# A change to a kernel

A Trainium2 kernel in raw Bass. Each change is traced through the code before it is run; then its result is given, and at the end why.

## The inputs

From the reference program:

~~~python
kernel_name = 'mk_gnn_preln_d1_gnn_r16_673c24'
~~~

The reference program's inputs, by name, type and shape:

~~~text
x: float32 [1024, 512]
src: int32 [16384]
dst: int32 [16384]
L0_gnn_cond: float32 [16, 256, 512]
L0_gnn_bn_w: float32 [512]
L0_gnn_bn_b: float32 [512]
L0_gnn_gcn_in_w: float32 [512, 512]
L0_gnn_gcn_in_b: float32 [512]
L0_gnn_gcn_out_w: float32 [512, 512]
L0_gnn_gcn_out_b: float32 [512]
L0_gnn_Wq: float32 [4, 512, 512]
L0_gnn_Wk: float32 [4, 512, 512]
L0_gnn_Wv: float32 [4, 512, 512]
L0_gnn_Wo: float32 [4, 512, 512]
L0_gnn_ln2_w: float32 [4, 512]
L0_gnn_ln2_b: float32 [4, 512]
L0_gnn_ln3_w: float32 [4, 512]
L0_gnn_ln3_b: float32 [4, 512]
L0_gnn_geglu_w: float32 [4, 512, 4096]
L0_gnn_geglu_b: float32 [4, 4096]
L0_gnn_ffo_w: float32 [4, 2048, 512]
L0_gnn_ffo_b: float32 [4, 512]
~~~

## The kernel

This version passes the check below. Parts that the changes do not touch are left out, as marked.

~~~python
import concourse.bass as bass
from concourse import mybir
from contextlib import ExitStack
def gnn_preln_kernel(
    nc: bass.Bass,
    x: bass.AP,
    src: bass.AP,
    dst: bass.AP,
    condT: bass.AP,
    pieces: bass.AP,
    cols: bass.AP,
    rows: bass.AP,
    out: bass.AP,
):
    f32 = mybir.dt.float32
    f32r = mybir.dt.float32r
    f16 = mybir.dt.float16
    i32 = mybir.dt.int32
    i16 = mybir.dt.int16
    ALU = mybir.AluOpType
    ACT = mybir.ActivationFunctionType
    AX = mybir.AxisListType
    P = 128
    N, D = x.shape
    NT, KC = N // P, D // P
    GROUPS = condT.shape[0]
    M = condT.shape[3] // 2
    PAIRS = 4
    E = src.shape[0] * src.shape[1]
    CHUNKS = E // P
    HALF = N // 2
    L = (pieces.shape[0] - 10) // 32
    UNITS = GROUPS * PAIRS
    MG = 8
    PIECES = 4 * MG
    FIRST_PIECES = 10
    SETS = 2 * (MG - 1)
    A11, A12, A22, S1, S2, S3, S4 = range(7)
    A21 = S1
    DOWN_PIECE = [2, 6, 10, 14, 18, 22, 25, 28]
    AHEAD_PIECE = [5, 9, 13, 17, 21, 29, 30, 31]
    LOADS = (PIECES - SETS) // 2
    SET_PIECES = [DOWN_PIECE[q] + 1 + c for q in range(MG - 1) for c in range(2)]
    FIRST_ORDER = (0, 1, 2, 3, 8, 9, 4, 5, 6, 7)
    COL = {"bn_w": 0, "bn_b": 4, "ln2_w": 8, "ln2_b": 24, "ln3_w": 40, "ln3_b": 56, "geglu_b": 72}
    EPS = 1e-5
    FLUSHES = 3
    FLUSH = (CHUNKS + NT - 1) // FLUSHES
    SLOTS = CHUNKS + NT
    RING = 8
    HEAVY, PICKS = 1024.0, 32
    G_FIRST, G_STEP = 15, 14
# ... lines 53 to 59 stand in the diff
    ROUND = 1.5 * 2.0 ** 23
    FAR = 2.0 ** 14
    DECODE_AT = 11
    Q_SCALE = 0.125
    assert NT == GROUPS and L * 32 == 128 and FLUSH * FLUSHES == CHUNKS + NT - 1 and CHUNKS == P
    assert MID_LOW == MID_HIGH and FAR > 2 * DIGIT and FAR * (2 * P) < 2.0 ** 24
    assert (E + N) * (1 + 2.0 ** -8) < HEAVY * (PICKS - 1)
    assert P * SHIFT * MINUS == -(MID_LOW + DIGIT * MID_HIGH) and FLUSH * P + 1 <= 2 * MID_LOW + 1
    assert (FLUSH * P + 1) * DIGIT - DIGIT * MID_HIGH - MID_LOW < 2.0 ** 24 and MID_LOW + DIGIT * MID_HIGH < 2.0 ** 24
    with ExitStack() as ctx:
        def sb(name, shape, dt, where=ctx):
            return where.enter_context(nc.sbuf_tensor(name, shape, dt))
        def sem(name):
            return ctx.enter_context(nc.semaphore(name))
        stage = sb("stage", [P, 2, 1024], f32)
        o_full = sb("o_full", [P, PAIRS, P], f32)
        full = sb("full", [P, 2, D], f32)
        bias_row = sb("bias_row", [P, D], f32)
        cols_sb = sb("cols_sb", [P, cols.shape[1]], f32)
        ident = sb("ident", [P, P], f32)
        mhalf = sb("mhalf", [P, NT], f32)
        exp_table = sb("exp_table", [P, 1], f32)
        digit_c = sb("digit_c", [P, 1], f32)
        stats = sb("stats", [P, 2, 6], f32)
        mv = sb("mv", [P, 2], f32)
        veps = sb("veps", [P, 1], f32)
        rstd = sb("rstd", [P, 1], f32)
        nmx = sb("nmx", [P, 2], f32)
        rsum = sb("rsum", [P, 2], f32)
        rinv = sb("rinv", [P, 2], f32)
        deg = sb("deg", [P, NT], f32)
        dinv = sb("dinv", [P, NT], f32)
        bn = sb("bn", [P, 8], f32)
        x_stats = sb("x_stats", [P, NT, 6], f32)
        x_mv = sb("x_mv", [P, NT, 2], f32)
        x_veps = sb("x_veps", [P, NT], f32)
        x_rstd = sb("x_rstd", [P, NT], f32)
        index = sb("index", [P, 1], f32)
        need = sb("need", [P, 1], f32)
        rows_sum = sb("rows_sum", [P, NT], f32)
        heavy = sb("heavy", [P, NT], f16)
        seat = sb("seat", [P, NT], f32)
        seats = sb("seats", [P, PICKS], f32)
        steps = sb("steps", [P, 32], f32)
        stairs = sb("stairs", [P, 33], f32)
        x_nm = sb("x_nm", [P, NT], f32)
        first_c = sb("first_c", [P, 1], f32)
        start_c = sb("start_c", [P, NT], f32)
        def overlay(*uses):
            made = []
            for use in uses:
                with ExitStack() as where:
                    made.append([sb(*one, where) for one in use])
            big = max(sum(size(one) for one in use) for use in uses)
            ctx.enter_context(nc.sbuf_tensor(f"room_of_{uses[0][0][0]}", [P, big], mybir.dt.int8))
            return made
        def size(one):
            n = 2 if one[2] in (f16, i16) else 4
            for d in one[1][1:]:
                n *= d
            return n
        (oT_hi, oT_lo), (z2_b, z2_c), (sums_s,) = overlay(
            [("oT_hi", [P, PAIRS, P], f32r), ("oT_lo", [P, PAIRS, P], f32r)],
            [("z2_b", [P, D], f32), ("z2_c", [P, D], f32)],
            [("sums_s", [P, 4, 256], f32)])
        (h,), (oh_s, oh_d, iota0, iota1, shift, minus, before, ones16, ind, ge, per_col, need_row), (_, raw0) = overlay(
            [("h", [P, NT, D], f32)],
            [("oh_s", [P, RING, P], f16), ("oh_d", [P, RING, HALF], f16), ("iota0", [P, SLOTS + 1], f16),
             ("iota1", [P, HALF], f16), ("shift", [P, HALF], f16), ("minus", [P, P], f16),
             ("before", [P, P], f16), ("ones16", [P, P], f16), ("ind", [P, NT, P], f16),
             ("ge", [P, SLOTS], f16), ("per_col", [P, NT], f16), ("need_row", [P, P], f16)],
            [("over_h", [P, 2, 1024], f32), ("raw0", [P, 2, 1024], f32)])
        (w_hi,), (_, dig_h, xs_a) = overlay(
            [("w_hi", [P, 4, KC, D], f32r)],
            [("over_wq_hi", [P, KC, D], f32), ("dig_h", [P, NT, HALF], f32), ("xs_a", [P, NT // 2, D], f32)])
        (w_lo,), (_, dig_l, xs_b) = overlay(
            [("w_lo", [P, 4, KC, D], f32r)],
            [("over_wq_lo", [P, KC, D], f32), ("dig_l", [P, NT, HALF], f32), ("xs_b", [P, NT // 2, D], f32)])
        (at_hi,), (far,), cond, xT3 = overlay(
            [("at_hi", [P, NT, N], f32r)],
# ... lines 140 to 201 left out
        def batches(f):
            made = [batch_of(j) for j in range(FLUSH * f, FLUSH * (f + 1)) if coded_by_scalar(j)]
            return [b for n, b in enumerate(made) if n == 0 or b != made[n - 1]]
# ... lines 205 to 208 left out
        def stair_by_vector(c):
            return c > G_FIRST and (c - G_FIRST) % G_STEP == 0
# ... lines 211 to 228 left out
        ps = ctx.enter_context(nc.psum_tensor("ps", [P, 8, 512], f32))
# ... lines 230 to 266 left out
        g_mm, xs_hi_ok, xs_lo_ok, agg_mm, gcn_ok = (
            sem("g_mm"), sem("xs_hi_ok"), sem("xs_lo_ok"), sem("agg_mm"), sem("gcn_ok"))
# ... lines 269 to 348 left out
        def _(sp):
# ... lines 350 to 440 left out
            for half, buf in enumerate((xs_a, xs_b)):
# ... lines 442 to 622 left out
        def _(act):
# ... lines 624 to 702 left out
            for t in range(NT):
                end = G_DONE[t] + 10 if t < NT - 1 else CHUNKS
# ... lines 705 to 1033 left out
        def _(dve):
            dve.sem_inc(o_part_ok, 2)
            dve.sem_inc(h_att, 1)
            def norm_stats(k, parts):
                for n, part in enumerate(parts):
# ... lines 1039 to 1122 left out
                dve.wait_ge(bn_ok, 2)
                dve.tensor_tensor(sh, cols_sb[:, COL["bn_b"]:COL["bn_b"] + KC], sh, ALU.subtract).then_inc(bn_ok, 1)
            def scatter(c):
                if c >= RING:
                    dve.wait_ge(oh_used, c - RING + 1)
                if stair_by_vector(c):
                    dve.tensor_scalar(oh_d[:, c % RING, 0:SLOTS + 1], iota0[:, :], chunk[:, c:c + 1], 2.0,
                                      ALU.is_lt, ALU.mult)
                dve.tensor_scalar(oh_d[:, c % RING, 2 * P:4 * P].bitcast(f32), lane_of, lane[:, c:c + 1],
                                  pay_word[:, c:c + 1], ALU.is_equal, ALU.mult).then_inc(oh_ok, 1)
            def cond_low(n, slot, part, raw):
                wait_apart(dve, c_hi, 2 * n + part + 1)
                place = slice(2 * part, 2 * part + 2)
                dve.tensor_tensor(cond_lo[slot][:, place, :].rearrange("p k n -> p (k n)"), raw[:, part, :],
                                  bits(cond_hi[slot][:, place, :].rearrange("p k n -> p (k n)")), ALU.subtract)\
                    .then_inc(c_lo, 1)
            def xs_low(t):
                dve.wait_ge(xs_hi_ok, t + 1)
                dve.scalar_tensor_tensor(xs_lo[:, t, :], ps[:, 4 + t % 4, :], dinv[:, t:t + 1], bits(xs_hi[:, t, :]),
                                         ALU.mult, ALU.subtract).then_inc(xs_lo_ok, 1)
            def first_w_low(n):
                dve.wait_ge(w_hi_ok, n + 1)
                which = max(FIRST_ORDER[n] - 2, 0) // 2
                dve.tensor_tensor(attn_place(1, which, n % 2), stage[:, n % 2, :], bits(attn_place(0, which, n % 2)),
                                  ALU.subtract).then_inc(w_ok, 1)
            def low_equal():
                dve.wait_ge(d_low_ok, 2)
                dve.tensor_scalar(d_low[:, :, :], d_low[:, :, :], 0.0, None, ALU.is_equal).then_inc(d_oh_ok, 1)
            def y_of(k):
                dve.wait_ge(bn_ok, 3)
                dve.tensor_scalar(y_place(k), x0T[:, k, :], bn[:, k:k + 1], bn[:, KC + k:KC + k + 1], ALU.mult, ALU.add)\
                    .then_inc(bnf_ok, 1)
            def y_low(k):
                if k < 2:
                    dve.wait_ge(bnf_ok, k + 1)
                else:
                    dve.wait_ge(y_far, k - 1)
                dve.wait_ge(y_hi, k + 1)
                dve.tensor_tensor(yT_lo[:, k, :], y_place(k), bits(yT_hi[:, k, :]), ALU.subtract).then_inc(y_lo, 1)
            def scatters(first, end):
                for c in range(first, end):
                    scatter(c)
            batch_stats(0)
            low_equal()
            batch_stats(1)
            dve.wait_ge(pay_ok, 3)
            dve.wait_ge(pos_ok, 5)
            scatters(0, 8)
            batch_scale()
            for k in range(2):
                y_of(k)
            scatters(8, 10)
            y_low(0)
            dve.wait_ge(deg_mm, 1)
            dve.tensor_copy(stairs_of, ps[:, 2, 0:P]).then_inc(fold_ok, 1)
            y_low(1)
            dve.wait_ge(w_ok, 1)
            first_w_low(1)
            scatters(10, 13)
            y_low(2)
            dve.wait_ge(deg_mm, 2)
            dve.tensor_scalar(stairs[0:32, 0:32], ps[0:32, 2, P:P + 32], 0.5, None, ALU.mult).then_inc(stairs_ok, 1)
            dve.tensor_scalar(stairs[0:32, 32:33], ps[0:32, 2, P:P + 1], -0.25, None, ALU.mult).then_inc(stairs_ok, 1)
            dve.wait_ge(stairs_ok, 2)
            dve.tensor_scalar(stairs[0:32, 0:APART_BY_VECTOR], stairs[0:32, 0:APART_BY_VECTOR], stairs[0:32, 32:33], None,
                              ALU.add).then_inc(stairs_ok, 1)
            dve.wait_ge(stairs_ok, 3)
            for q in range(4):
                last = dve.scalar_tensor_tensor(deg[32 * q:32 * q + 32, :], stairs[0:32, q:32:4], 1.0,
                                                stairs[0:32, q + 1:33:4], ALU.add, ALU.subtract)
            last.then_inc(deg_ok, 1)
            scatters(13, G_FIRST + 1)
            y_low(3)
            for c in range(G_FIRST + 1, CHUNKS):
                scatter(c)
                if c == 40:
                    strips()
                    dve.tensor_scalar(ge[0:NT, :], iota0[0:NT, 0:SLOTS], first_c[0:NT, 0:1], None, ALU.is_ge)\
                        .then_inc(ge_ok, 1)
                if c == 64:
                    dve.wait_ge(ge_mm, 1)
                    dve.tensor_scalar(bank_i[0:1, :], ps[0:1, 3, 0:SLOTS], float(HALF), -float(HALF),
                                      ALU.mult, ALU.add).then_inc(bank_ok, 1)
                if c - 12 in G_DONE:
                    xs_low(G_DONE.index(c - 12))
            to, of, w, upper = (srt[:, n, :] for n in range(4))
            to_1 = pay[:, :, :].rearrange("p a c -> p (a c)")[:, 0:SLOTS]
            dve.wait_ge(oh_used, CHUNKS)
            dve.tensor_copy(to, ps[:, 0, 0:SLOTS]).then_inc(srt_ok, 1)
            dve.tensor_copy(of, ps[:, 1, 0:SLOTS]).then_inc(srt_ok, 1)
            dve.wait_ge(srt_ok, 2)
            dve.tensor_tensor(to_1, ps[:, 0, 1:SLOTS + 1], to, ALU.subtract).then_inc(srt_ok, 1)
            dve.tensor_tensor(of, ps[:, 1, 1:SLOTS + 1], of, ALU.subtract).then_inc(srt_ok, 1)
            dve.wait_ge(srt_ok, 4)
            dve.tensor_scalar(upper, to_1, HALF + 1.0, None, ALU.is_ge).then_inc(srt_ok, 1)
            dve.tensor_scalar(w, to_1, 1.0, None, ALU.is_ge).then_inc(srt_ok, 1)
            dve.tensor_scalar(minus_of, of, -FAR, DIGIT, ALU.mult, ALU.add).then_inc(srt_ok, 1)
            dve.wait_ge(srt_ok, 6)
            dve.scalar_tensor_tensor(to, upper, -float(HALF), to_1, ALU.mult, ALU.add).then_inc(srt_ok, 1)
            dve.scalar_tensor_tensor(w, upper, DIGIT - 1.0, w, ALU.mult, ALU.add).then_inc(srt_ok, 1)
            dve.wait_ge(srt_ok, 9)
            dve.tensor_tensor(minus_of, minus_of, w, ALU.subtract).then_inc(srt_ok, 1)
            def one_hots(j):
                n, slot = CHUNKS + j, j % RING
                s_place, d_place = ring_of(j)
                if j >= 2 * RING:
                    dve.wait_ge(oh_used, n - 2 * RING + 1)
                if not coded_by_scalar(j):
                    dve.tensor_scalar(s_place[:, slot, :], iota0[:, 0:P], of[:, j:j + 1], w[:, j:j + 1],
                                      ALU.is_equal, ALU.mult)
                dve.tensor_scalar(d_place[:, slot, :], iota1[:, :], to[:, j:j + 1], None, ALU.is_equal)\
                    .then_inc(oh_ok, 1)
            def take_low(f, t):
                dve.wait_ge(a_digit, NT * f + t + 1)
                dve.scalar_tensor_tensor(low_of(f, t), high_of(f, t), -DIGIT, ps[:, t, :],
                                         ALU.mult, ALU.add).then_inc(a_low, 1)
            def add_middle(t):
                dve.wait_ge(a_low, NT + t + 1)
                dve.tensor_tensor(both_of(0, t), both_of(0, t), both_of(1, t), ALU.add).then_inc(a_acc, 1)
            def at_low(t):
                dve.wait_ge(a_hi, t + 1)
                dve.scalar_tensor_tensor(at_lo[:, t, :], at16[:, t, :], FLUSHES * MID_LOW,
                                         bits(at_hi[:, t, :]), ALU.add, ALU.subtract).then_inc(a_lo, 1)
            def add_last(t):
                dve.wait_ge(a_acc, t + 1)
                dve.wait_ge(a_low, NT * FLUSHES - NT + t + 1)
                dve.tensor_tensor(at16[:, t, :], both_of(2, t), both_of(0, t), ALU.add).then_inc(a_dec, 1)
            for j in range(FLUSH * FLUSHES):
                one_hots(j)
                if j == 1:
                    xs_low(NT - 1)
                if j >= FLUSH and j % FLUSH == DECODE_AT:
                    for t in range(NT):
                        take_low(j // FLUSH - 1, t)
                    if j // FLUSH == 2:
                        for t in range(NT):
                            add_middle(t)
            def pick_rows():
                dve.wait_ge(seat_ok, 1)
                dve.wait_ge(iota_ok, 4)
                dve.tensor_tensor(pick[0][:, :, :], seats[:, :].unsqueeze(1).broadcast_to([P, NT, PICKS]),
                                  seat[:, :].unsqueeze(2).broadcast_to([P, NT, PICKS]), ALU.is_equal)\
                    .then_inc(pick_ok, 1)
            def take_picked(use, n):
                dve.wait_ge(pick_mm, 3 * use + n + 1)
                out = lo_c[use][0:PICKS, (n - 1) * HALF:n * HALF] if n else xs_c[use][0:PICKS, :]
                dve.tensor_copy(out, ps[0:PICKS, NT - 1, :]).then_inc(picked, 1)
            last = FLUSHES - 1
            take_low(last, 0)
            add_last(0)
            for t in range(1, 4):
                take_low(last, t)
            add_last(1)
            for t in range(4, 6):
                take_low(last, t)
            add_last(2)
            for t in range(6, NT):
                take_low(last, t)
            for t in range(3, NT):
                add_last(t)
            for t in range(2):
                at_low(t)
            dve.wait_ge(a_hi, NT)
            dve.tensor_scalar(heavy[:, :], rows_sum[:, :], HEAVY, None, ALU.is_ge).then_inc(heavy_ok, 1)
            at_low(2)
            dve.wait_ge(order_mm, 1)
            dve.wait_ge(heavy_ok, 1)
# ... lines 1290 to 1672 left out
        def _(pe):
            def product(bank, steps, first=True, last=True):
                n = len(steps)
                for i, (l_hi, l_lo, r_hi, r_lo) in enumerate(steps):
# ... lines 1677 to 1715 left out
            for c in range(CHUNKS):
# ... lines 1717 to 1748 left out
                if c in G_AT:
                    t, k = G_AT[c]
# ... lines 1751 to 1785 left out
            def aggregate():
                spare = NT - 1
                early = 5
                def one(s, t):
# ... lines 1790 to 1793 left out
                def half(t, which):
                    for s in range(which * NT // 2, (which + 1) * NT // 2):
                        last = one(s, t)
# ... lines 1797 to 1827 left out
                for s, tiles in ((0, range(0, 6)), (1, range(0, 6)), (0, range(6, spare)), (1, range(6, spare)),
# ... lines 1829 to 1832 left out
                    for t in tiles:
                        if s == 0:
                            free(t)
                        one(s, t)
# ... lines 1837 to 2203 left out
~~~

## The check

Each version is built for the chip and then run in the instruction-level simulator with its race detector on. The run must end, and the outputs must be finite and agree with the reference within bounds. A version can fail by a data race, a semaphore race, a deadlock, NaN or inf, wrong values, a read of memory that it has not written, or a refusal by the build. The simulator fills memory that was never written with NaN and refuses most reads of bytes that still belong to an earlier tile. The race detector takes semaphore waits and drains, with what follows from them, as order. Queue order serves between TensorE's matmuls and transposes, except in the row-tile case below; on another engine it does not order a compute instruction's write after an earlier compute instruction's read, whatever the distance. It also counts as data races, when nothing orders them, two engines on one PSUM bank and 32-partition quadrant, reads included; two matmuls from different row tiles of one tiling mode into one bank and quadrant; and two Pool instructions in which different Q7 cores both read or both write the same 16 partitions, the cores being counted from each operand's start partition. A wait on an engine's compute instruction covers its earlier compute instructions. Most reads of SBUF or PSUM bytes last written under another tensor's name are refused, padding included.

## Change 1, to the kernel above

~~~diff
--- before.py
+++ after.py
@@ -53,7 +53,7 @@
     APART_BY_VECTOR = 9
     OPEN_KS, OPEN_TILES = 2, 4
     G_GROUPS = [(t, k) for t in range(8) for k in range(4) if t >= OPEN_TILES or k >= OPEN_KS]
-    G_AT = {G_FIRST + 1 + 9 * n // 2: one for n, one in enumerate(G_GROUPS)}
+    G_AT = {G_FIRST - 3 + 9 * n // 2: one for n, one in enumerate(G_GROUPS)}
     G_DONE = [at for at, (t, k) in G_AT.items() if k == 3]
     DIGIT, MID_LOW, MID_HIGH = 5776.0, 2880.0, 2880.0
     SHIFT, MINUS = 545.0, -238.5
~~~

### Trace

1. The diff has one hunk. The base of `G_AT` drops from `G_FIRST + 1` = 16 to `G_FIRST - 3` = 12. This moves every chunk index at which TensorE issues a group (t, k). `G_DONE` is derived from `G_AT`, so ScalarE's `end = G_DONE[t] + 10` and VectorE's `if c - 12 in G_DONE` move too. Touched: PSUM banks 4 to 7, `yT_hi`/`yT_lo`, `xs_hi`, `xs_lo`, and semaphores `g_mm`, `xs_hi_ok`, `xs_lo_ok`. No shape or size changes.

2. Tables. `G_GROUPS` has 4 × 2 + 4 × 4 = 24 entries, n = 0..23, and the offset is 9n // 2. The old keys run 16..119, the new keys 12..115. k == 3 falls at n = 1, 3, 5, 7, 11, 15, 19, 23. Old `G_DONE` = 20, 29, 38, 47, 65, 83, 101, 119. New `G_DONE` = 16, 25, 34, 43, 61, 79, 97, 115. Keys stay distinct, and all are below `CHUNKS` = 128.

3. First trip: does group (0, 2) at c = 12 find its operand? VectorE runs `scatters(10, 13)`, then `y_low(2)`, and only then waits `deg_mm` >= 2. Chunk 12's one-hot and the low part for k = 2 therefore both precede anything needing later TensorE progress. `scatter(12)` itself needs `oh_used` >= 5. On VectorE's side no cycle appears. Group (0, 3) comes at c = 16, and `y_low(3)` follows `scatters(13, 16)`, whose last wait is `oh_used` >= 8. That also closes on the VectorE side. Where TensorE opens k = 0, 1 of tiles 0..3, and where `y_hi` is made, is left out, so whether the opening precedes c = 12 stays undecided.

4. Middle trip: bank reuse by tile 4. Bank 4 + 4 % 4 = 4 is rewritten from n = 8, c = 12 + 36 = 48. Its old reader `xs_low(0)` sits at c = 16 + 12 = 28. Tile 7 begins at n = 20, c = 102, against `xs_low(3)` at c = 55. The spacing of 20 and 47 chunks is the same as before, since both move by 4. No new crossing arises there.

5. Last trip of VectorE's loop `for c in range(G_FIRST + 1, CHUNKS)`, c = 16..127. The old triggers were 32, 41, 50, 59, 77, 95, 113, 131. The value 131 lies outside, so t = 7 was served only by `if j == 1: xs_low(NT - 1)`. The new triggers are 28, 37, 46, 55, 73, 91, 109, 127. The value 127 is inside, so `xs_low(7)` is issued after `scatter(127)`, and the unchanged j == 1 line issues it again.

6. Does the first copy hang? It waits `xs_hi_ok` >= 8. ScalarE serves t = 7 with `end = CHUNKS`, so after its share of the chunks. VectorE has already issued `scatter(127)`, so nothing printed makes ScalarE or TensorE need more from VectorE. No deadlock follows from the printed code.

7. Do the two copies clash with each other? Both write `xs_lo[:, 7, :]` on VectorE. Between them stand `dve.wait_ge(srt_ok, 4)`, 6 and 9, met by later VectorE instructions, and such a wait covers earlier ones. That pair is ordered.

8. Does the second copy still own bank 7? It reads `ps[:, 4 + t % 4, :]` = bank 7. The digit products of the next phase use `ps[:, t, :]` for t = 0..7, as `take_low` shows, so TensorE overwrites bank 7 in flush 0. In the passing code `xs_lo_ok` reaches 8 only at j == 1. Now it reaches 8 at c = 127 and 9 at j == 1. A TensorE guard of eight `xs_lo_ok` increments is released before the second read. The other feed, `oh_ok` of `one_hots(0)` and `one_hots(1)`, also fires before `xs_low(NT - 1)` in VectorE order.

9. The exact TensorE wait is left out. The natural count is one increment per tile, as `xs_hi_ok, t + 1` shows. Under it, TensorE writes bank 7 from j = 0 while VectorE reads bank 7, all quadrants, with no order between them. The Trainium skill's page on PSUM says that two engines on one bank and quadrant at once collide, reads included, and asks for a semaphore guard by bank. Nothing printed makes TensorE wait for the ninth increment.

10. The consequence in values: the second copy could compute `xs_lo` for tile 7 from digit sums instead of x·W, which would be wrong values. The unordered access itself is reported first. `xs_lo` is also rewritten after `xs_lo_ok` has announced it. Increments of `xs_lo_ok` all come from VectorE in order, so no separate semaphore race follows.

11. Weighing. The duplicate `xs_low(7)` is certain from the printed arithmetic (115 + 12 = 127 < 128). Its read of bank 7 against TensorE's digit products is the strongest fault and forecasts a data race. The early opening at c = 12 is a lesser, undecided risk of wrong values or a stall. Wrong values rank second.

Verdict before the run: it fails with a data race (chance of passing: 4 in 100).

### Result

The version failed with a data race.

~~~text
PsumBankConflict: PSUM bank conflict (core 0): PE WRITE(ps) and the earlier DVE READ(ps) both use PSUM bank 7, partitions 0-31, and nothing orders them: the earlier instruction is DVE instruction #250 and engine PE is only synchronized with DVE instructions through #245.
Prior Instruction I-6073 : DVE TensorScalarPtr wait:S[xs_hi_ok]>=8 out=[dt.float32r@xs_lo_set+3584:[[4096, 128], [1, 512]]] in=[dt.float32@ps_set+3584:[[4096, 128], [1, 512]], dt.float32@dinv_set+7:[[8, 128], [1, 1]], dt.float32@xs_hi_set+3584:[[4096, 128], [1, 512]]] op0=AluOpType.mult reverse0=False op1=AluOpType.subtract reverse1=False apply_transpose=False is_tensor_scalar_addr=False is_scalar_tensor_tensor=True is_tensor_tensor_scan=False negate_second_output=False  update:S[xs_lo_ok]++1
Current Instruction I-13103 :  PE Matmult wait:S[xs_lo_ok]>=8 out=[dt.float32@ps_set+3584:[[4096, 128], [1, 512]]] in=[dt.float16@shift_set:[[512, 128], [1, 512]], dt.float16@minus_set:[[128, 128], [1, 128]]] start_tensor_calc=True stop_tensor_calc=False tile_size=(128, 128) tile_position=(0, 0) 
~~~

## Trying a fix

Steps 5, 8 and 9 found it: DVE #250 is the second `xs_low(7)`, reading bank 7, while PE's `xs_lo_ok` >= 8 was met by the first. The loop must skip tile 7, so that the eighth increment again comes from j == 1, where the passing kernel puts it.

~~~diff
--- before.py
+++ after.py
@@ -1204,5 +1204,5 @@
                     dve.tensor_scalar(bank_i[0:1, :], ps[0:1, 3, 0:SLOTS], float(HALF), -float(HALF),
                                       ALU.mult, ALU.add).then_inc(bank_ok, 1)
-                if c - 12 in G_DONE:
+                if c - 12 in G_DONE[:NT - 1]:
                     xs_low(G_DONE.index(c - 12))
             to, of, w, upper = (srt[:, n, :] for n in range(4))
~~~

The slice drops only the trigger at c = 127; the other seven keep their places, and `xs_lo_ok` again ends at 8, after the only read of tile 7. PE's wait for 8 then covers that read. The earlier groups stay. What remains is the opening of tile 0 before c = 12, in left-out lines: if it came later, values would be wrong. The run reached the digit products without such a report, so a pass is likely. Chance of passing: 83 in 100.

The patched version passed the check.

The run confirms that the patch cures the fault in the simulator; the patched version was not run on a chip. It gives up only the extra call and keeps base 12. "the only read of tile 7" is too wide: it is VectorE's only one; ScalarE likely reads the bank for `xs_hi` in left-out lines. A run that a race stops compares no outputs. The run that passed does compare them.

## Why change 1 failed

The deciding rule, from the check and the Trainium skill's page on PSUM, is that two engines on one bank and quadrant need order, reads included. Before the change the last trigger lay outside the loop, so the j == 1 call made the final increment and a count of one per tile covered every read by `xs_low`. A chip is exposed as well: an overlap raises PSUM_COLLISION and can corrupt the read, and a later read would take what TensorE has since written to bank 7.

The trace in hindsight. The forecast was right. Step 5 decided it, and steps 8 and 9 carried it to bank 7. Step 9 guessed the left-out TensorE wait as one increment per tile, and the message confirms it for bank 7 with `xs_lo_ok` >= 8. The write that the message names is not yet a product of one-hots: it is the matmul of `shift` and `minus`, with `start_tensor_calc=True`, so it needs none of the `oh_ok` feed of step 8. Step 3 left open whether the opening of k = 0, 1 precedes c = 12; the patched version keeps base 12 and passes, so the early groups do no harm that the check sees. The wrong values of step 10 were never shown, since the run stopped at the race, and the patched version has no second copy to cause them.

To carry over. When a schedule table is shifted, recompute every trigger derived from it against the loop bounds, and look for a last entry that was handled by a separate call because it used to fall outside. A duplicated call also adds a semaphore increment, so an unchanged wait can be met before the last read.
